# Two-layer transformer forward pass with recurrent, cross, plain and routed attention

A Trainium2 kernel in raw Bass, and a series of changes to it. Each change is traced through the code, then its result is given.

The kernel keeps the residual stream of all eight batches in the SBUF tensor `G.X` and runs one stage after another: weight preparation, recurrent attention, cross attention, a quantised feed-forward, plain attention, a second cross attention, routing, and routed attention in `second_ffn`. Each attention stage gives every engine that it uses its own loop over `NB` batches. TensorE does transposes and matmuls into PSUM banks, VectorE does layernorms, reductions and residual adds, ScalarE does the exponentials, and GpSimd does the reciprocal square roots. Inside a stage semaphores order the engines, with thresholds that grow with the batch index, and `Chain` links VectorE instructions to each other. Between stages `end_stage` clears and frees the semaphores in `held` and then places an all-engine barrier.

## The inputs

The reference program's inputs, by name, type and shape:

~~~text
x: float32 [8, 256, 128]
ctx_1024: float32 [8, 512, 128]
mask_Bx1xSxS2_ik1: int32 [8, 1, 256, 512]
L0_attn_q: float32 [128]
L0_attn_k: float32 [128]
L0_attn_log_decay: float32 [16]
L0_attn_norm_weight: float32 [128]
L0_attn_o_w: float32 [128, 128]
L0_xattn_Wq: float32 [128, 128]
L0_xattn_bq: float32 [128]
L0_xattn_Wk: float32 [128, 128]
L0_xattn_bk: float32 [128]
L0_xattn_Wv: float32 [128, 128]
L0_xattn_bv: float32 [128]
L0_xattn_Wo: float32 [128, 128]
L0_xattn_bo: float32 [128]
L0_ffn_W_in: float32 [128, 512]
L0_ffn_b_in: float32 [512]
L0_ffn_W_out: float32 [512, 128]
L0_ffn_b_out: float32 [128]
L1_attn_w_lhs: float32 [1, 1, 128]
L1_attn_w_rhs: float32 [1, 1, 128]
L1_xattn_wq: float32 [128, 128]
L1_xattn_bq: float32 [128]
L1_xattn_wk: float32 [128, 128]
L1_xattn_bk: float32 [128]
L1_xattn_wv: float32 [128, 128]
L1_xattn_bv: float32 [128]
L1_xattn_wo: float32 [128, 128]
L1_xattn_bo: float32 [128]
L1_ffn_ln_g: float32 [128]
L1_ffn_ln_b: float32 [128]
L1_ffn_w_qkv: float32 [3072, 128]
L1_ffn_w_lo: float32 [128, 1024]
L1_ffn_rt_q: float32 [2, 128]
L1_ffn_rt_kv: float32 [2, 128]
L1_ffn_qnorm_g: float32 [2, 128]
L1_ffn_cnorm_g: float32 [2, 128]
L1_ffn_null_kv: float32 [2, 2, 16, 1, 64]
L1_ffn_w_q: float32 [2, 1024, 128]
L1_ffn_w_kv: float32 [2, 2048, 128]
L1_ffn_w_out: float32 [2, 128, 1024]
~~~

## The kernel

This version passes the check below. Parts that the changes do not touch are left out, as marked.

~~~python
import math
from contextlib import ExitStack
import concourse.bass as bass
from concourse import mybir
F32 = mybir.dt.float32
BF16 = mybir.dt.bfloat16
I32 = mybir.dt.int32
ACT = mybir.ActivationFunctionType
ALU = mybir.AluOpType
AX_X = mybir.AxisListType.X
NB = 8
S = 256
T = S // 128
C = 128
S2 = 512
KC = S2 // 128
NH = 16
DK = C // NH
NP = NH // 2
BIG = 1e30
LN_EPS = 1e-5
FF = 512
FC = FF // 128
ROUND = 12582912.0
Q_PARTS = (0, 0, 1, 0, 2, 1)
K_PARTS = (0, 1, 0, 2, 0, 1)
# ... lines 27 to 29 left out
    def turn(self, b):
        if self.n:
            assert self.n == self.per, (self.sem, self.n)
        self.base, self.n = b * self.per, 0
# ... lines 34 to 38 left out
    def close(self):
        assert self.n == self.per, ("steps per turn", self.sem, self.n, self.per)
PASSED = [None]
def hold(eng, sem, n):
    eng.wait_ge(sem, n)
    eng.sem_inc(PASSED[0], 1)
def flat(ap):
    return ap.rearrange("p a b -> p (a b)")
def layernorm(nc, v, link, xin, xout, st, mv, rs_in, rs, rstd_asked, rstd_ready, turn):
    for t in range(T):
        link(nc.vector.bn_stats(st[:, t, :], xin[:, t, :]), alone=True)
        link(nc.vector.bn_aggr(mv[:, t, :], st[:, t, :]))
    nc.vector.tensor_scalar(rs_in[:, :], mv[:, :, 1], LN_EPS, None, ALU.add).then_inc(rstd_asked, 1)
    v.wait_ge(rstd_ready, turn)
    for t in range(T):
        ins = nc.vector.tensor_scalar(xout[:, t, :], xin[:, t, :], mv[:, t, 0:1], rs[:, t:t + 1],
                                      ALU.subtract, ALU.mult)
        if t < T - 1:
            link(ins)
    return ins
def pool_rsqrt(nc, pool, rs, rs_in, half, rstd_asked, rstd_ready, turn):
    pool.wait_ge(rstd_asked, turn)
    nc.gpsimd.tensor_tensor(rs[:, :], rs_in[:, :], half[:, 0:T], ALU.pow).then_inc(rstd_ready, 1)
def transposes(nc, bank, src, ident):
    for i in range(src.shape[1]):
        ins = nc.tensor.transpose(bank[:, 128 * i:128 * i + 128], src[:, i, :], ident)
    return ins
class StageSemaphores:
    def __init__(self, nc):
        self.nc, self.held = nc, []
    def __call__(self, name):
        self.held.append(self.nc.alloc_semaphore(name=name))
        return self.held[-1]
    def end_stage(self):
        self.nc.clear_and_free_semaphores(self.held)
        self.nc.all_engine_barrier()
        self.held = []
def load_constants(nc, ctx, G):
    sem = lambda n: ctx.enter_context(nc.semaphore(n))
    cin, cast = sem("const_in"), sem("const_cast")
    PASSED[0] = sem("passed")
    with nc.Block() as block:
        @block.sync
        def _(sp):
            sp.dma_start(G.cf[:, :], G.d["const_f32"]).then_inc(cin, 16)
            sp.dma_start(G.cb[:, :], G.d["const_bf16"]).then_inc(cin, 16)
            sp.dma_start(G.X[:, :, :], G.d["x"].rearrange("b (t p) c -> p (b t) c", p=128)).then_inc(cin, 16)
            sp.wait_ge(cin, 48)
        @block.vector
        def _(v):
            nc.vector.memset(G.nhalf[:, :], -0.5).then_inc(cast, 1)
            nc.vector.memset(G.ones_f[:, :], 1.0).then_inc(cast, 1)
            nc.vector.memset(G.ones_b[:, :], 1.0).then_inc(cast, 1)
            v.wait_ge(cast, 3)
def prepare_weights(nc, ctx, G):
# ... lines 94 to 102 left out
    with stack:
        raw = stack.enter_context(nc.sbuf_tensor("w_raw", [128, 96 + 5 , 128], F32))
        qk = stack.enter_context(nc.sbuf_tensor("w_qk", [128, 4], F32))
        ld = stack.enter_context(nc.sbuf_tensor("w_ld", [16, 1], F32))
        wtmp = stack.enter_context(nc.sbuf_tensor("w_tmp", [128, FC, 128], F32))
        win = stack.enter_context(nc.sbuf_tensor("w_ffin", [128, FF], F32))
        wam = stack.enter_context(nc.sbuf_tensor("w_amax", [128, 4, FC], F32))
# ... lines 110 to 112 left out
        with nc.Block() as block:
# ... lines 114 to 160 left out
            def _(pe):
                pe.wait_ge(w_in, n_in())
                for i in range(26):
                    if i >= 8:
                        pe.wait_ge(moved, i - 7)
                    k = min(4, 101 - 4 * i)
                    if i == 25:
                        k = 1
                    transposes(nc, G.bank[i % 8], raw[:, 4 * i:4 * i + k, :], G.ident).then_inc(turned, 1)
                pe.wait_ge(moved, 26)
                transposes(nc, G.bank[0], win[:, :].rearrange("p (k c) -> p k c", c=128), G.ident).then_inc(wi_ps, 1)
                pe.wait_ge(wi_q, 1)
                transposes(nc, G.bank[1], wtmp[:, :, :], G.ident).then_inc(wi_ps2, 1)
                pe.wait_ge(qk_ready, 1)
                nc.tensor.matmul(G.bank[2][:, 0:1], G.headsum, qk[:, 2:3], start=True, stop=True).then_inc(qk_ps, 1)
                nc.tensor.matmul(G.bank[3][:, 0:1], G.headspread, ld[:, :], start=True, stop=True).then_inc(ld_ps, 1)
            @block.scalar
            def _(act):
                act.wait_ge(w_in, n_in())
                gain = {**{i: (i - 8) // 2 for i in range(8, 12)}, **{i: 2 + (i - 12) // 4 for i in range(12, 20)}}
                for i in range(26):
                    act.wait_ge(turned, i + 1)
                    k = 1 if i == 25 else 4
                    if i < 24:
                        dst = flat(G.wt[:, 4 * i:4 * i + k, :])
                    else:
                        dst = flat(G.lt[:, 4 * (i - 24):4 * (i - 24) + k, :])
                    src = G.bank[i % 8][:, 0:128 * k]
                    if i in gain:
                        nc.scalar.activation(dst, src, ACT.Copy, scale=G.v_gain[:, gain[i]:gain[i] + 1]).then_inc(moved, 1)
                    else:
                        nc.scalar.copy(dst, src).then_inc(moved, 1)
                act.wait_ge(ld_ps, 1)
                nc.scalar.activation(qk[:, 3:4], G.bank[3][:, 0:1], ACT.Exp, scale=-1.0).then_inc(e_ready, 1)
            @block.vector
            def _(v):
# ... lines 197 to 215 left out
                v.wait_ge(wi_ps, 1)
                quantise(lambda k: G.bank[0][:, 128 * k:128 * k + 128], lambda k: wtmp[:, k, :]).then_inc(wi_q, 1)
                v.wait_ge(wi_ps2, 1)
                link(nc.vector.tensor_copy(G.wff_in[:, :], G.bank[1][:, :]))
# ... lines 220 to 233 left out
                                w.rearrange("c (p j d) -> c j d p", p=NP, j=2)[:, j]))
                qk_w = flat(G.wt[:, 0:16, :]).rearrange("c (h a d) -> c h a d", a=2, d=32)
                qk_r = flat(G.wrot[:, :, :]).rearrange("c (h a d) -> c h a d", a=2, d=32)
                link(nc.vector.tensor_scalar(qk_r[:, :, 0, :], qk_w[:, :, 1, :], -1.0, None, ALU.mult))
                link(nc.vector.tensor_copy(qk_r[:, :, 1, :], qk_w[:, :, 0, :]))
def recurrent_attention(nc, ctx, G):
    sem = G.sem
    xn_ready, xnT_ps, sq_ready, ms_ps, r_asked, r_ready = (sem(n) for n in
        ("ra_xn_ready", "ra_xnT_ps", "ra_sq_ready", "ra_ms_ps", "ra_r_asked", "ra_r_ready"))
    l_asked, l_ready, chain = sem("ra_l_asked"), sem("ra_l_ready"), sem("ra_chain")
    out_ps = sem("ra_out_ps")
    stack = ExitStack()
    with stack:
        sb = lambda n, s, dt=F32: stack.enter_context(nc.sbuf_tensor("ra_" + n, s, dt))
        xb, xn = sb("xb", [128, T, C]), sb("xn", [128, T, C])
        st, mv, ri, rs = sb("st", [128, T, 6]), sb("mv", [128, T, 2]), sb("ri", [128, T]), sb("rs", [128, T])
        qi, qr = sb("qi", [128, T]), sb("qr", [128, T])
        drive, oT, sq = sb("drive", [128, S]), sb("oT", [128, S]), sb("sq", [128, S])
        with nc.Block() as block:
            @block.vector
            def _(v):
                link = Chain(v, chain, 11)
                with v.Fori(0, NB) as b:
                    link.turn(b)
                    link(nc.vector.tensor_copy(xb[:, :, :], G.X[:, bass.ds(b * T, T), :]))
                    layernorm(nc, v, link, xb, xn, st, mv, ri, rs, l_asked, l_ready, b + 1).then_inc(xn_ready, 1)
                    v.wait_ge(xnT_ps, b + 1)
                    link(nc.vector.tensor_scalar(drive[:, :], G.bank[0][:, 0:S], G.v_qk[:, 0:1], None, ALU.mult))
                    link(nc.vector.tensor_tensor_scan(oT[:, :], G.lam[:, :], drive[:, :], 0.0, ALU.mult, ALU.add))
                    nc.vector.tensor_tensor(sq[:, :], oT[:, :], oT[:, :], ALU.mult).then_inc(sq_ready, 1)
                    v.wait_ge(ms_ps, b + 1)
                    nc.vector.tensor_scalar(qi[:, :], G.bank[1][:, 0:T], 1.0 / C, 1e-6, ALU.mult, ALU.add).then_inc(r_asked, 1)
                    v.wait_ge(r_ready, b + 1)
                    v.wait_ge(out_ps, b + 1)
                    for t in range(T):
                        link(nc.vector.scalar_tensor_tensor(out=xb[:, t, :], in0=G.bank[2][:, 128 * t:128 * t + 128],
                                                            scalar=qr[:, t:t + 1], in1=xb[:, t, :],
                                                            op0=ALU.mult, op1=ALU.add), alone=True)
                    link(nc.vector.tensor_copy(G.X[:, bass.ds(b * T, T), :], xb[:, :, :]))
                link.close()
            @block.gpsimd
            def _(pool):
                with pool.Fori(0, NB) as b:
                    pool_rsqrt(nc, pool, rs, ri, G.nhalf, l_asked, l_ready, b + 1)
                    pool_rsqrt(nc, pool, qr, qi, G.nhalf, r_asked, r_ready, b + 1)
            @block.tensor
            def _(pe):
                with pe.Fori(0, NB) as b:
                    pe.wait_ge(xn_ready, b + 1)
                    transposes(nc, G.bank[0], xn, G.ident).then_inc(xnT_ps, 1)
                    pe.wait_ge(sq_ready, b + 1)
                    for t in range(T):
                        ins = nc.tensor.matmul(G.bank[1][:, t:t + 1], sq[:, 128 * t:128 * t + 128], G.ones_f[:, 0:1],
                                               start=True, stop=True)
                    ins.then_inc(ms_ps, 1)
                    for t in range(T):
                        ins = nc.tensor.matmul(G.bank[2][:, 128 * t:128 * t + 128], oT[:, 128 * t:128 * t + 128],
                                               G.lt[:, 0, :], start=True, stop=True)
                    ins.then_inc(out_ps, 1)
def cross_attention(nc, ctx, G, layer, masked):
    sem = lambda n: G.sem(f"x{layer}_{n}")
    xn_ready, xnT_ps, xnT_ready, ctx_in, ctxT_ps, ctxT_ready = (sem(n) for n in
        ("xn_ready", "xnT_ps", "xnT_ready", "ctx_in", "ctxT_ps", "ctxT_ready"))
    mask_in, maskq_ready, maskT_ps, maskT_ready = (sem(n) for n in ("mask_in", "maskq_ready", "maskT_ps", "maskT_ready"))
    qk_ps, v_ps, v_ready, split_ready, stack_in = (sem(n) for n in ("qk_ps", "v_ps", "v_ready", "split_ready", "stack_in"))
    max_ps, max_done, mxT_ps, negm_ready, negm_in = (sem(n) for n in ("max_ps", "max_done", "mxT_ps", "negm_ready", "negm_in"))
    sc_ps, exp_done, pv_done, on_ready, oT_ps, oT_ready, out_ps = (sem(n) for n in
# ... lines 301 to 307 left out
    SCALE = float(DK) ** -0.5
    STEPS = NP * (KC // 2)
    stack = ExitStack()
    with stack:
        sb = lambda n, s, dt=F32: stack.enter_context(nc.sbuf_tensor(f"x{layer}_" + n, s, dt))
# ... lines 313 to 317 left out
        QS, KS = sb("QS", [128, NP, S], BF16), sb("KS", [128, NP, S2], BF16)
        va = sb("va", [128, KC, NH, DK + 1])
        mx, negm = sb("mx", [128, T, NH]), sb("negm", [NH, S], BF16)
        P = [sb(f"P{i}", [128, 2, 2, S]) for i in range(3)]
# ... lines 322 to 325 left out
        O = G.bank[7][:, 0:T * NH * (DK + 1)].rearrange("p (t h e) -> p t h e", t=T, e=DK + 1)
        with nc.Block() as block:
# ... lines 328 to 346 left out
            @block.gpsimd
            def _(pool):
                with pool.Fori(0, NB) as b:
                    pool_rsqrt(nc, pool, rs, ri, G.nhalf, l_asked, l_ready, b + 1)
# ... lines 351 to 409 left out
            def _(act):
                act.wait_ge(vset, 3)
                with act.Fori(0, NB) as b:
                    act.wait_ge(ctxT_ps, b + 1)
                    nc.scalar.copy(cxT[:, :], G.bank[1][:, :]).then_inc(ctxT_ready, 1)
                    act.wait_ge(v_ps, b + 1)
                    nc.scalar.copy(va[:, :, :, 0:DK], G.bank[5][:, :].rearrange("p (k h e) -> p k h e", k=KC, e=DK)).then_inc(v_ready, 1)
                    for s in range(STEPS):
                        act.wait_ge(sc_ps, b * STEPS + (s + 1))
                        if s >= 3:
                            act.wait_ge(pv_done, b * STEPS + (s - 2))
                        for i in range(2):
                            nc.scalar.activation(flat(P[s % 3][:, i, :, :]), G.bank[2 * (s % 3) + i][:, :], ACT.Exp,
                                                 scale=SCALE).then_inc(exp_done, 1)
            @block.tensor
            def _(pe):
                pe.wait_ge(vset, 3)
                with pe.Fori(0, NB) as b:
# ... lines 428 to 441 left out
                    pe.wait_ge(xnT_ready, b + 1)
                    nc.tensor.matmul(G.bank[3][:, 0:S], G.wqk[:, layer, 0, :], xnT[:, :], start=True, stop=True).then_inc(qk_ps, 1)
                    for k in range(KC):
                        at = slice(128 * k, 128 * k + 128)
# ... lines 446 to 495 left out
                    pe.wait_ge(on_ready, b + 1)
                    transposes(nc, G.bank[6], on, G.ident).then_inc(oT_ps, 1)
                    pe.wait_ge(oT_ready, b + 1)
                    for t in range(T):
                        at = slice(128 * t, 128 * t + 128)
                        nc.tensor.matmul(G.bank[0][:, at], oT[:, at], Wo, start=True, stop=False)
                        ins = nc.tensor.matmul(G.bank[0][:, at], G.ones_f[0:1, 0:128], bo, start=False, stop=True)
                    ins.then_inc(out_ps, 1)
def first_ffn(nc, ctx, G):
    sem = lambda n: G.sem("ff_" + n)
    l_asked, l_ready, xn_ready, xnT_ps, chain = sem("l_asked"), sem("l_ready"), sem("xn_ready"), sem("xnT_ps"), sem("chain")
    am_asked, am_ready, xq_ready, hid_ps, hid_ready = (sem(n) for n in ("am_asked", "am_ready", "xq_ready", "hid_ps", "hid_ready"))
    scaled, hm_asked, hm_ready, hq_ready, out_ps, chain2, chain3 = (sem(n) for n in
        ("scaled", "hm_asked", "hm_ready", "hq_ready", "out_ps", "chain2", "chain3"))
    stack = ExitStack()
    with stack:
        sb = lambda n, s, dt=F32: stack.enter_context(nc.sbuf_tensor("ff_" + n, s, dt))
# ... lines 513 to 515 left out
        H = sb("H", [128, NB, FC, S])
# ... lines 517 to 527 left out
        with nc.Block() as block:
            @block.vector
            def _(v):
                link = Chain(v, chain, 8)
                with v.Fori(0, NB) as b:
                    link.turn(b)
                    link(nc.vector.tensor_copy(xb[:, :, :], G.X[:, bass.ds(b * T, T), :]))
                    layernorm(nc, v, link, xb, xn, st, mv, ri, rs, l_asked, l_ready, b + 1).then_inc(xn_ready, 1)
                    hold(v, xnT_ps, b + 1)
                    link(nc.vector.tensor_copy(xT[:, bass.ds(b * S, S)], G.bank[0][:, 0:S]))
# ... lines 538 to 546 left out
                with v.Fori(0, NB) as b:
                    link2.turn(b)
                    quantise(link2, xq[:, :], xT[:, bass.ds(b * S, S)], 0).then_inc(xq_ready, 1)
                    for i in range(2):
                        v.wait_ge(hid_ready, b * 2 + (i + 1))
# ... lines 552 to 561 left out
                with v.Fori(0, NB) as b:
                    link3.turn(b)
                    quantise(link3, hq[:, :, :], H[:, bass.ds(b, 1), :, :].rearrange("p a k s -> p (a k) s"), 1).then_inc(hq_ready, 1)
                    v.wait_ge(out_ps, b + 1)
                    link3(nc.vector.tensor_tensor(flat(xb[:, :, :]), flat(G.X[:, bass.ds(b * T, T), :]), G.bank[6][:, 0:S], ALU.add), alone=True)
# ... lines 567 to 569 left out
            def _(pool):
                with pool.Fori(0, NB) as b:
                    pool_rsqrt(nc, pool, rs, ri, G.nhalf, l_asked, l_ready, b + 1)
                pool.wait_ge(am_asked, 1)
                nc.gpsimd.partition_all_reduce(amx[:, 0:1], am1[:, 1:2], 128, bass.bass_isa.ReduceOp.max).then_inc(am_ready, 1)
                pool.wait_ge(hm_asked, 1)
                nc.gpsimd.partition_all_reduce(amx[:, 1:2], am1[:, 1:2], 128, bass.bass_isa.ReduceOp.max).then_inc(hm_ready, 1)
            @block.scalar
            def _(act):
                with act.Fori(0, NB) as b:
                    for i in range(2):
                        act.wait_ge(hid_ps, b * 2 + (i + 1))
                        for k in range(2 * i, 2 * i + 2):
                            ins = nc.scalar.activation(hb[:, k, :], G.bank[1 + i][:, S * (k % 2):S * (k % 2) + S], ACT.Gelu,
                                                       bias=G.v_bin[:, k:k + 1])
                        ins.then_inc(hid_ready, 1)
# ... lines 586 to 605 left out
def plain_attention(nc, ctx, G):
# ... lines 607 to 611 left out
    with stack:
        sb = lambda n, s, dt=F32: stack.enter_context(nc.sbuf_tensor("pa_" + n, s, dt))
# ... lines 614 to 616 left out
        with nc.Block() as block:
            @block.vector
            def _(v):
                link = Chain(v, chain, 10)
                with v.Fori(0, NB) as b:
                    link.turn(b)
                    link(nc.vector.tensor_copy(xb[:, :, :], G.X[:, bass.ds(b * T, T), :]))
                    layernorm(nc, v, link, xb, xn, st, mv, ri, rs, l_asked, l_ready, b + 1).then_inc(xn_ready, 1)
                    v.wait_ge(xnT_ps, b + 1)
                    nc.vector.tensor_scalar(rhs[:, :], G.bank[0][:, 0:S], G.v_wl[:, 1:2], None, ALU.mult).then_inc(xnT_ready, 1)
# ... lines 627 to 639 left out
            @block.gpsimd
            def _(pool):
                with pool.Fori(0, NB) as b:
                    pool_rsqrt(nc, pool, rs, ri, G.nhalf, l_asked, l_ready, b + 1)
            @block.scalar
            def _(act):
                with act.Fori(0, NB) as b:
                    act.wait_ge(max_ready, b + 1)
                    for t in range(T):
                        nc.scalar.activation(P[:, t, :], G.bank[1][:, S * t:S * t + S], ACT.Exp, bias=nm[:, t:t + 1],
                                             accum_out=rsum[:, t:t + 1]).then_inc(p_ready, 1)
            @block.tensor
            def _(pe):
                with pe.Fori(0, NB) as b:
                    pe.wait_ge(xn_ready, b + 1)
                    transposes(nc, G.bank[0], xn, G.ident).then_inc(xnT_ps, 1)
                    pe.wait_ge(xnT_ready, b + 1)
                    pe.wait_ge(lhs_ready, b + 1)
# ... lines 658 to 672 left out
def route(nc, ctx, G):
    sem = lambda n: G.sem("rt_" + n)
    x_ready, xT_ps, xT_ready, s_ps, s_done, rows_in = (sem(n) for n in ("x_ready", "xT_ps", "xT_ready", "s_ps", "s_done", "rows_in"))
    chain, chain2, bias_ready, exp_done, ln_done, aset, t_ready = (sem(n) for n in
        ("chain", "chain2", "bias_ready", "exp_done", "ln_done", "aset", "t_ready"))
    sel_ready, selT_ps, ksel_in, ksel_ready = sem("sel_ready"), sem("selT_ps"), sem("ksel_in"), sem("ksel_ready")
    l_asked, l_ready, y_kept = sem("l_asked"), sem("l_ready"), sem("y_kept")
    R, N, NQW = 80, 192, 64
    K_Q, K_KV = 32, 128
    EPS = [max(4.0 * 0.7 ** i, 0.03) for i in range(20)]
    LAST = max(4.0 * 0.7 ** 20, 0.03)
    stack = ExitStack()
    with stack:
        sb = lambda n, s, dt=F32: stack.enter_context(nc.sbuf_tensor("rt_" + n, s, dt))
        xb, y, xT = sb("xb", [128, T, C]), sb("y", [128, T, C]), sb("xT", [128, S])
        st, mv, ri, rs = sb("st", [128, T, 6]), sb("mv", [128, T, 2]), sb("ri", [128, T]), sb("rs", [128, T])
        RQ, RK = sb("RQ", [4, NB, S - 64]), sb("RK", [4, NB, S - 64])
        s, t, e = sb("s", [R, N]), sb("t", [R, N]), sb("e", [R, N])
        logk, smax, na, M, mb, sm, L, kk = (sb(n, [R, 1]) for n in ("logk", "smax", "na", "M", "mb", "sm", "L", "kk"))
        sc, w, top, thr, cnt = sb("sc", [R, N]), sb("w", [R, N]), sb("top", [R, 16, 8]), sb("thr", [R, 1]), sb("cnt", [R, 1])
        gt, eq, cum, sel, selb = sb("gt", [R, N]), sb("eq", [R, N]), sb("cum", [R, N]), sb("sel", [R, N]), sb("selb", [R, N], BF16)
        with nc.Block() as block:
            @block.sync
            def _(sp):
                sp.wait_ge(s_done, 2 * NB)
                sp.wait_ge(aset, 5)
                for g in range(2):
                    sp.dma_start(s[24 * g:24 * g + 24, 0:NQW], RQ[g:g + 1, :, :]).then_inc(rows_in, 16)
                    sp.dma_start(s[64 + 8 * g:72 + 8 * g, :], RK[2 + g:3 + g, :, :]).then_inc(rows_in, 16)
                sp.wait_ge(sel_ready, 1)
                for g in range(2):
                    sp.dma_start(G.ksel[0:1, g, :, 1:N + 1], selb[64 + 8 * g:72 + 8 * g, :]).then_inc(ksel_in, 16)
                sp.wait_ge(ksel_in, 32)
            @block.gpsimd
            def _(pool):
                with pool.Fori(0, NB) as b:
                    pool_rsqrt(nc, pool, rs, ri, G.nhalf, l_asked, l_ready, b + 1)
            @block.tensor
            def _(pe):
                with pe.Fori(0, NB) as b:
                    pe.wait_ge(x_ready, b + 1)
                    transposes(nc, G.bank[0], y, G.ident).then_inc(xT_ps, 1)
                    pe.wait_ge(xT_ready, b + 1)
                    nc.tensor.matmul(G.bank[1][0:4, 0:S], G.rt[:, :], xT[:, :], start=True, stop=True).then_inc(s_ps, 1)
                pe.wait_ge(sel_ready, 1)
                nc.tensor.transpose(G.bank[2][0:NQW, 0:R], sel[:, 0:NQW], G.ident[0:R, 0:R]).then_inc(selT_ps, 1)
            @block.scalar
            def _(act):
                for i in range(1, 21):
                    act.wait_ge(bias_ready, i)
                    eps = EPS[i] if i < 20 else LAST
                    if i < 20:
                        nc.scalar.activation(e[:, :], t[:, :], ACT.Exp, bias=mb[:, :], scale=1.0 / eps, accum_out=sm[:, :]).then_inc(exp_done, 1)
                        act.wait_ge(exp_done, i)
                        nc.scalar.activation(L[:, :], sm[:, :], ACT.Ln).then_inc(ln_done, 1)
                    else:
                        nc.scalar.activation(sc[:, :], t[:, :], ACT.Exp, scale=1.0 / eps).then_inc(exp_done, 1)
            @block.vector
            def _(v):
                nc.vector.memset(s[:, 0:NQW], 0.0).then_inc(aset, 1)
                nc.vector.memset(s[:, NQW:N], -BIG).then_inc(aset, 1)
                nc.vector.memset(logk[0:64, :], math.log(K_Q * 9 / 8)).then_inc(aset, 1)
                nc.vector.memset(logk[64:R, :], math.log(K_KV * 9 / 8)).then_inc(aset, 1)
                nc.vector.memset(G.ksel[:, :, :, 0:1], 0.0).then_inc(aset, 1)
                link = Chain(v, chain2, 6)
                with v.Fori(0, NB) as b:
                    link.turn(b)
                    link(nc.vector.tensor_copy(xb[:, :, :], G.X[:, bass.ds(b * T, T), :]))
                    layernorm(nc, v, link, xb, y, st, mv, ri, rs, l_asked, l_ready, b + 1).then_inc(x_ready, 1)
                    hold(v, x_ready, b + 1)
                    nc.vector.tensor_copy(G.Y[:, bass.ds(b * T, T), :], y[:, :, :]).then_inc(y_kept, 1)
                    v.wait_ge(xT_ps, b + 1)
                    nc.vector.tensor_copy(xT[:, :], G.bank[0][:, 0:S]).then_inc(xT_ready, 1)
                    hold(v, s_ps, b + 1)
                    for dst, at in ((RQ, NQW), (RK, 0)):
                        nc.vector.tensor_copy(dst[:, bass.ds(b, 1), :].rearrange("p a s -> p (a s)"),
                                              G.bank[1][0:4, at:at + N]).then_inc(s_done, 1)
                link.close()
                link = Chain(v, chain, 10 ** 6)
                v.wait_ge(y_kept, NB)
                v.wait_ge(rows_in, 64)
                link(nc.vector.tensor_reduce(smax[:, :], s[:, :], AX_X, ALU.max))
                link(nc.vector.memset(na[0:64, :], EPS[0] * (math.log(NQW) - math.log(K_Q * 9 / 8))))
                link(nc.vector.memset(na[64:R, :], EPS[0] * (math.log(N) - math.log(K_KV * 9 / 8))))
                for i in range(1, 20):
                    eps = EPS[i]
                    link(nc.vector.tensor_scalar(t[:, :], s[:, :], na[:, :], None, ALU.min))
                    link(nc.vector.tensor_tensor(M[:, :], smax[:, :], na[:, :], ALU.min))
                    nc.vector.tensor_scalar(mb[:, :], M[:, :], -1.0 / eps, None, ALU.mult).then_inc(bias_ready, 1)
                    v.wait_ge(ln_done, i)
                    link(nc.vector.tensor_scalar(L[:, :], L[:, :], logk[:, :], eps, ALU.subtract, ALU.mult))
                    link(nc.vector.tensor_tensor(na[:, :], L[:, :], M[:, :], ALU.add))
                nc.vector.tensor_scalar(t[:, :], s[:, :], na[:, :], 0.0, ALU.subtract, ALU.min).then_inc(bias_ready, 1)
                v.wait_ge(exp_done, 20)
                link(nc.vector.scalar_tensor_tensor(out=sc[:, :], in0=sc[:, :], scalar=2.0 ** -126, in1=sc[:, :],
                                                    op0=ALU.is_ge, op1=ALU.mult))
                src = sc
                for r in range(16):
                    link(nc.vector.max(top[:, r, :], src[:, :]))
                    if r < 15:
                        link(nc.vector.match_replace(w[:, :], top[:, r, :], src[:, :], -1.0))
                    src = w
# ... lines 775 to 783 left out
                link(nc.vector.tensor_scalar(cum[:, :], cum[:, :], cnt[:, :], None, ALU.is_le))
                link(nc.vector.tensor_tensor(eq[:, :], eq[:, :], cum[:, :], ALU.mult))
                link(nc.vector.tensor_tensor(sel[:, :], gt[:, :], eq[:, :], ALU.add))
                nc.vector.tensor_scalar(selb[:, :], sel[:, :], 1.0, BIG, ALU.subtract, ALU.mult).then_inc(sel_ready, 1)
                v.wait_ge(selT_ps, 1)
                link(nc.vector.memset(G.rcount[:, :, :], 1.0))
                link(nc.vector.memset(G.selq[:, :, :, :], 0.0))
                sT = G.bank[2][0:NQW, 0:48].rearrange("n (g b w) -> n g b w", g=2, w=3)
                for wi, (p0, ti) in enumerate(((0, 0), (64, 0), (0, 1))):
                    link(nc.vector.tensor_copy(G.selq[p0:p0 + 64, ti, :, :], sT[:, :, :, wi]))
                for wi, (p0, ti) in enumerate(((64, 0), (0, 1), (64, 1))):
                    for g in range(2):
                        link(nc.vector.tensor_tensor(G.rcount[p0:p0 + 64, ti, :], G.rcount[p0:p0 + 64, ti, :], sT[:, g, :, wi], ALU.add))
                link(nc.vector.reciprocal(G.rcount[:, :, :], G.rcount[:, :, :]))
def second_ffn(nc, ctx, G):
# ... lines 799 to 806 left out
    D, W = 64, 64
    NA = 3
    GR = 4
    QN = (S, 192, 192)
    KN = (S, 193, 193)
    KB = (128, 65, 65)
    QB = (128, 64, 64)
    TILES = (((0, 128, 0, 128), (128, 128, 64, 192)),) + (((0, 128, 0, 129), (128, 64, 0, 193)),) * 2
    PROJ = (20, 12, 12)
    EVAC = (4, 12, 12)
# ... lines 817 to 821 left out
    with stack:
        sb = lambda n, s, dt=F32: stack.enter_context(nc.sbuf_tensor("sf_" + n, s, dt))
# ... lines 824 to 828 left out
        Q, K, V = sb("Q", [128, NP, S]), sb("K", [128, NP, S]), sb("V", [128, T, NH, D + 1])
        mx, negm, mrow = sb("mx", [128, T, 2, NP]), sb("negm", [NH, S], BF16), sb("mrow", [1, 2, NP, S], BF16)
        ksel = sb("ksel", [1, 2, 193], BF16)
        P = [sb(f"P{i}", [128, 2, 384]) for i in range(4)]
# ... lines 833 to 835 left out
        O = [G.bank[6 + t][:, 0:4 * (D + 1)].rearrange("p (h e) -> p h e", e=D + 1) for t in range(T)]
# ... lines 837 to 841 left out
        with nc.Block() as block:
            @block.sync
            def _(sp):
                with sp.Fori(0, NB) as b:
                    for a in range(NA):
                        sp.wait_ge(negm_ready, b * NA + (a + 1))
                        sp.dma_start(mrow[0:1, :, :, :], negm[:, :]).then_inc(negm_in, 16)
                    hold(sp, negm_in, b * (16 * NA) + 16 * NA)
            @block.gpsimd
            def _(pool):
                with pool.Fori(0, NB) as b:
                    pool_rsqrt(nc, pool, rs, ri, G.nhalf, l_asked, l_ready, b + 1)
                    pool_rsqrt(nc, pool, qr, qi, G.nhalf, q_asked, q_ready, b + 1)
                    for i in range(16):
                        pool.wait_ge(rot_done, b * 16 + (i + 1))
                        dst = (Q if i < 8 else K)[:, i % 8, :]
                        nc.gpsimd.tensor_tensor(dst, tmp[i % 2][:, 0, :], tmp[i % 2][:, 1, :], ALU.add).then_inc(add_done, 1)
            @block.vector
            def _(v):
                nc.vector.memset(xhT[:, 0:1], 0.0).then_inc(fset, 1)
                nc.vector.memset(V[:, :, :, D:D + 1], 1.0).then_inc(fset, 1)
                nc.vector.memset(oT[1][:, :, 0:W], 0.0).then_inc(fset, 1)
                nc.vector.memset(negm[:, :], 0.0).then_inc(fset, 1)
                v.wait_ge(fset, 4)
                link = Chain(v, chain, 55)
                with v.Fori(0, NB) as b:
                    link.turn(b)
                    link(nc.vector.tensor_copy(xb[:, :, :], G.Y[:, bass.ds(b * T, T), :]), alone=True)
                    nc.vector.tensor_copy(ksel[:, :, :], G.ksel[:, :, bass.ds(b, 1), :].rearrange("p g a n -> p (g a) n")).then_inc(ksel_ready, 1)
                    link(layernorm(nc, v, link, xb, xn, st, mv, ri, rs, l_asked, l_ready, b + 1))
                    link(nc.vector.tensor_tensor(qi[:, :], mv[:, :, 0], mv[:, :, 0], ALU.mult))
                    link(nc.vector.tensor_tensor(qi[:, :], qi[:, :], mv[:, :, 1], ALU.add))
                    nc.vector.tensor_scalar(qi[:, :], qi[:, :], 1e-24 / C, None, ALU.max).then_inc(q_asked, 1)
                    v.wait_ge(q_ready, b + 1)
                    for t in range(T):
                        ins = nc.vector.tensor_scalar(xh[:, t, :], xb[:, t, :], qr[:, t:t + 1], None, ALU.mult)
                        ins.then_inc(x_ready, 1)
                    v.wait_ge(xT_ps, b + 1)
                    nc.vector.tensor_scalar(xnT[:, :], G.bank[0][:, 0:S], G.v_lng[:, :], G.v_lnb[:, :], ALU.mult, ALU.add).then_inc(xT_ready, 1)
                    nc.vector.tensor_copy(xhT[:, 1:1 + S], G.bank[0][:, S:2 * S]).then_inc(xT_ready, 1)
                    for a in range(NA):
# ... lines 883 to 889 left out
                        for s_ in range(8):
                            t, u = s_ // GR, s_ % GR
                            _, nq, _, nk = TILES[a][t]
                            v.wait_ge(max_ps, b * (8 * NA) + (8 * a + s_ + 1))
                            nc.vector.tensor_reduce(mx[0:nq, t, :, 2 * u:2 * u + 2],
                                                    pair(s_)[0:nq, :, 0:2 * nk].rearrange("p j (c k) -> p j c k", c=2),
                                                    AX_X, ALU.max).then_inc(max_done, 1)
                        v.wait_ge(mxT_ps, b * NA + (a + 1))
                        nc.vector.tensor_scalar(negm[:, 0:QN[a]], G.bank[6][0:NH, 0:QN[a]], -1.0, None, ALU.mult).then_inc(negm_ready, 1)
                        for u in range(GR):
                            v.wait_ge(pv_ps, b * (NA * GR) + (a * GR + u + 1))
                            for t in range(T):
                                nq = TILES[a][t][1]
# ... lines 903 to 905 left out
                                nc.vector.tensor_tensor(on[0:nq, t, 4 * u:4 * u + 4, :], O[t][0:nq, :, 0:D],
                                                        rsum[0:nq, t, :].unsqueeze(2).broadcast_to([nq, 4, D]), ALU.mult).then_inc(on_done, 1)
                        v.wait_ge(out_ps, b * NA + (a + 1))
                        src = G.bank[4][:, 0:S]
                        if a == 0:
                            link(nc.vector.tensor_copy(flat(acc[:, :, :]), src))
                            link(nc.vector.tensor_copy(selq_b[:, :, :], G.selq[:, :, :, bass.ds(b, 1)].rearrange("p t g a -> p t (g a)")))
                            ins = nc.vector.tensor_copy(cnt_b[:, :], G.rcount[:, :, bass.ds(b, 1)].rearrange("p t a -> p (t a)"))
                        else:
                            ins = nc.vector.tensor_tensor(flat(acc[:, :, :]), flat(acc[:, :, :]), src, ALU.add)
                        ins.then_inc(acc_done, 1)
                    hold(v, acc_done, b * NA + NA)
                    link(nc.vector.tensor_copy(xb[:, :, :], G.X[:, bass.ds(b * T, T), :]))
                    for t in range(T):
                        link(nc.vector.scalar_tensor_tensor(out=xb[:, t, :], in0=acc[:, t, :], scalar=cnt_b[:, t:t + 1],
                                                            in1=xb[:, t, :], op0=ALU.mult, op1=ALU.add), alone=True)
                    link(nc.vector.tensor_copy(G.X[:, bass.ds(b * T, T), :], xb[:, :, :]))
                link.close()
            @block.scalar
            def _(act):
                act.wait_ge(fset, 4)
                with act.Fori(0, NB) as b:
                    for a in range(NA):
# ... lines 929 to 949 left out
                        for s_ in range(2 * GR):
                            u, part = s_ // 2, s_ % 2
                            act.wait_ge(sc_ps, b * (8 * NA) + (8 * a + s_ + 1))
                            if s_ >= 4:
                                act.wait_ge(pv_ps, b * (GR * NA) + (GR * a + s_ // 2 - 1))
                            n = 384 if part == 0 else 256
                            rows = 128 if part == 0 else KB[a]
                            nc.scalar.activation(P[s_ % 4][0:rows, :, 0:n], pair(s_)[0:rows, :, 0:n], ACT.Exp,
                                                 scale=0.125).then_inc(exp_done, 1)
                        for r in range(4):
                            act.wait_ge(tr_ps, b * (4 * NA) + (4 * a + r + 1))
                            if a == 0:
                                dst = oT[0][:, 2 * r:2 * r + 2, :]
# ... lines 963 to 967 left out
            def _(pe):
                pe.wait_ge(fset, 4)
                wt = lambda i, n=1: flat(G.wt[:, i:i + n, :])
                with pe.Fori(0, NB) as b:
                    pe.wait_ge(x_ready, b * T + T)
                    transposes(nc, G.bank[0], xn, G.ident)
                    for t in range(T):
                        ins = nc.tensor.transpose(G.bank[0][:, S + 128 * t:S + 128 * t + 128], xh[:, t, :], G.ident)
                    ins.then_inc(xT_ps, 1)
                    pe.wait_ge(xT_ready, b * 2 + 2)
                    for a in range(NA):
# ... lines 979 to 1038 left out
                        for s_ in range(2 * GR + 2):
# ... lines 1040 to 1060 left out
                            if s_ >= 3 and s_ % 2 == 1:
                                u = (s_ - 3) // 2
                                pe.wait_ge(exp_done, b * (8 * NA) + (8 * a + 2 * u + 2))
                                if u >= 1:
                                    pe.wait_ge(on_done, b * (NA * GR * T) + T * (a * GR + u))
                                PA, PB = P[(2 * u) % 4], P[(2 * u + 1) % 4]
                                kb = KB[a]
                                for c in range(2):
                                    for j in range(2):
                                        h, slot = 2 * (2 * u + c) + j, 2 * c + j
                                        VA, VB = V[:, 0, h, :], V[0:kb, 1, h, :]
# ... lines 1072 to 1084 left out
                                ins.then_inc(pv_ps, 1)
                        pe.wait_ge(on_done, b * (NA * GR * T) + T * GR * (a + 1))
                        for r in range(4):
                            for c in range(2):
# ... lines 1089 to 1094 left out
                            ins.then_inc(tr_ps, 1)
                        pe.wait_ge(tr_done, b * (4 * NA) + 4 * (a + 1))
                        w0 = (24, 80, 88)[a]
                        for t in range(T):
# ... lines 1099 to 1102 left out
def store(nc, ctx, G):
    out_done = ctx.enter_context(nc.semaphore("out_done"))
    with nc.Block() as block:
        @block.sync
        def _(sp):
            sp.dma_start(G.out.rearrange("b (t p) c -> p (b t) c", p=128), G.X[:, :, :]).then_inc(out_done, 16)
            sp.wait_ge(out_done, 16)
class Names:
    pass
STAGES = 6
def build(nc, d, out):
    with ExitStack() as ctx:
        G = Names()
        G.d, G.out = d, out
        G.sem = StageSemaphores(nc)
        sb = lambda n, s, dt=F32: ctx.enter_context(nc.sbuf_tensor(n, s, dt))
        G.PS = ctx.enter_context(nc.psum_tensor("PS", [128, 8, 512], F32))
# ... lines 1120 to 1122 left out
        G.cf = sb("const_f", list(d["const_f32"].shape))
        G.cb = sb("const_b", list(d["const_bf16"].shape), BF16)
        G.ident, G.headsum, G.cos, G.sin = G.cf[:, 0:128], G.cf[:, 128:256], G.cf[:, 256:512], G.cf[:, 512:768]
        G.headspread = G.cf[0:16, 768:896]
        G.ident_b = G.cb[:, 0:128]
        G.X = sb("X", [128, NB * T, C])
        G.Y = sb("Y", [128, NB * T, C])
        G.nhalf, G.ones_f, G.ones_b = sb("nhalf", [128, 64]), sb("ones_f", [128, 256]), sb("ones_b", [128, 512], BF16)
        G.lin = {n: sb("w_" + n, [128, 128]) for n in ("L0_xattn_Wq", "L0_xattn_Wk", "L0_xattn_Wv", "L0_xattn_Wo")}
        G.lt = sb("w_turned5", [128, 5, 128])
        G.wt = sb("w_turned96", [128, 96, 128])
        G.wrot = sb("w_rot", [128, 16, 128])
        G.wqk = sb("w_qk_perm", [128, 2, 2, 128])
# ... lines 1136 to 1138 left out
        G.v_bqk = sb("v_bqk", [128, 2, 2])
        G.rows = sb("rows", [1, 5, 128])
        G.nullk, G.nullv = sb("nullk", [128, 2, 8]), sb("nullv", [1, 2, NH, 64])
        G.lam = sb("lam", [128, S])
        load_constants(nc, ctx, G)
        prepare_weights(nc, ctx, G)
        G.sem.end_stage()
        if STAGES >= 1:
            recurrent_attention(nc, ctx, G)
            G.sem.end_stage()
        if STAGES >= 2:
            cross_attention(nc, ctx, G, 0, True)
            G.sem.end_stage()
        if STAGES >= 3:
            first_ffn(nc, ctx, G)
            G.sem.end_stage()
        if STAGES >= 4:
            plain_attention(nc, ctx, G)
            G.sem.end_stage()
        if STAGES >= 5:
            cross_attention(nc, ctx, G, 1, False)
            G.sem.end_stage()
        if STAGES >= 6:
            route(nc, ctx, G)
            G.sem.end_stage()
            second_ffn(nc, ctx, G)
            G.sem.end_stage()
        store(nc, ctx, G)
_INS = ['x', 'ctx_1024', 'mask_Bx1xSxS2_ik1', 'L0_attn_q', 'L0_attn_k', 'L0_attn_log_decay', 'L0_attn_norm_weight', 'L0_attn_o_w', 'L0_xattn_Wq', 'L0_xattn_bq', 'L0_xattn_Wk', 'L0_xattn_bk', 'L0_xattn_Wv', 'L0_xattn_bv', 'L0_xattn_Wo', 'L0_xattn_bo', 'L0_ffn_W_in', 'L0_ffn_b_in', 'L0_ffn_W_out', 'L0_ffn_b_out', 'L1_attn_w_lhs', 'L1_attn_w_rhs', 'L1_xattn_wq', 'L1_xattn_bq', 'L1_xattn_wk', 'L1_xattn_bk', 'L1_xattn_wv', 'L1_xattn_bv', 'L1_xattn_wo', 'L1_xattn_bo', 'L1_ffn_ln_g', 'L1_ffn_ln_b', 'L1_ffn_w_qkv', 'L1_ffn_w_lo', 'L1_ffn_rt_q', 'L1_ffn_rt_kv', 'L1_ffn_qnorm_g', 'L1_ffn_cnorm_g', 'L1_ffn_null_kv', 'L1_ffn_w_q', 'L1_ffn_w_kv', 'L1_ffn_w_out']
_OUTS = [((8, 256, 128), 'float32')]
def constants():
    import numpy as np
    import ml_dtypes
# ... lines 1172 to 1181 left out
    W = 64
# ... lines 1183 to 1198 left out
def kernel(**inputs):
# ... lines 1200 to 1207 left out
    for name, a in data.items():
        arrays[f"in_{name}_dram"] = a
        d[name] = nc.dram_tensor(f"in_{name}_dram", a.shape, _mybir.dt.from_np(a.dtype), kind="ExternalInput").ap()
    shape, dtype = _OUTS[0]
    out = nc.dram_tensor("out_0_dram", shape, _mybir.dt.from_np(_np.dtype(dtype)), kind="ExternalOutput").ap()
# ... lines 1213 to 1216 left out
~~~

## The check

Each version is built for the chip and then run in the instruction-level simulator with its race detector on. The run must end, and the outputs must be finite and agree with the reference within bounds. A version can fail by a data race (a PSUM bank conflict among them), a semaphore race, a deadlock, NaN or inf, wrong values, a read of memory that it has not written, or a refusal by the build. The simulator fills memory that was never written with NaN and refuses most reads of bytes that still belong to an earlier tile.

## Change 1, to the kernel above

~~~diff
--- before.py
+++ after.py
@@ -237,7 +237,7 @@
                 link(nc.vector.tensor_scalar(qk_r[:, :, 0, :], qk_w[:, :, 1, :], -1.0, None, ALU.mult))
                 link(nc.vector.tensor_copy(qk_r[:, :, 1, :], qk_w[:, :, 0, :]))
 def recurrent_attention(nc, ctx, G):
-    sem = G.sem
+    sem = lambda n: ctx.enter_context(nc.semaphore(n))
     xn_ready, xnT_ps, sq_ready, ms_ps, r_asked, r_ready = (sem(n) for n in
         ("ra_xn_ready", "ra_xnT_ps", "ra_sq_ready", "ra_ms_ps", "ra_r_asked", "ra_r_ready"))
     l_asked, l_ready, chain = sem("ra_l_asked"), sem("ra_l_ready"), sem("ra_chain")
@@ -291,7 +291,7 @@
                                                G.lt[:, 0, :], start=True, stop=True)
                     ins.then_inc(out_ps, 1)
 def cross_attention(nc, ctx, G, layer, masked):
-    sem = lambda n: G.sem(f"x{layer}_{n}")
+    sem = lambda n: ctx.enter_context(nc.semaphore(f"x{layer}_{n}"))
     xn_ready, xnT_ps, xnT_ready, ctx_in, ctxT_ps, ctxT_ready = (sem(n) for n in
         ("xn_ready", "xnT_ps", "xnT_ready", "ctx_in", "ctxT_ps", "ctxT_ready"))
     mask_in, maskq_ready, maskT_ps, maskT_ready = (sem(n) for n in ("mask_in", "maskq_ready", "maskT_ps", "maskT_ready"))
~~~

The change makes `recurrent_attention` and `cross_attention` enter their semaphores on `ctx`, held until `build` ends, instead of taking them from `G.sem`. Two things are to be checked: whether the semaphores of both `cross_attention` calls and of `recurrent_attention` fit the pool together with those of every later stage, and whether `end_stage` still separates the stages when its `held` list lacks theirs.

`recurrent_attention` asks `sem` for 10 names: six in its first tuple, then `l_asked`, `l_ready`, `chain` and `out_ps`. The printed lines of `cross_attention` use 30: tuples of 6, 4, 5, 5 and 7, plus `l_asked`, `l_ready` and `vset`. Its two calls pass layers 0 and 1, so `f"x{layer}_{n}"` makes two distinct sets, 60 in all by the printed lines. `load_constants` holds 3 more on `ctx`. Of the later stages, the printed lines of `second_ffn` use the most, 25. The sum is 98. The Trainium skill's page "Trainium Architecture — The Big Picture" gives 256 hardware semaphores per NeuronCore, of which some are reserved, so the pool has room.

`end_stage` calls `self.nc.clear_and_free_semaphores(self.held)` and then `self.nc.all_engine_barrier()`. For these stages `held` is empty, so nothing is cleared, but the barrier does not depend on the list and still separates the stages. The uncleared semaphores keep their final counts, `xn_ready` 8 for instance. They stay allocated until `build` ends, so no later stage receives one, and each threshold such as `b + 1` counts on a semaphore of its own call.

Verdict: it passes the check.

Result: the version passed the check.

## Change 2, to the kernel above

~~~diff
--- before.py
+++ after.py
@@ -676,7 +676,6 @@
     chain, chain2, bias_ready, exp_done, ln_done, aset, t_ready = (sem(n) for n in
         ("chain", "chain2", "bias_ready", "exp_done", "ln_done", "aset", "t_ready"))
     sel_ready, selT_ps, ksel_in, ksel_ready = sem("sel_ready"), sem("selT_ps"), sem("ksel_in"), sem("ksel_ready")
-    l_asked, l_ready, y_kept = sem("l_asked"), sem("l_ready"), sem("y_kept")
     R, N, NQW = 80, 192, 64
     K_Q, K_KV = 32, 128
     EPS = [max(4.0 * 0.7 ** i, 0.03) for i in range(20)]
@@ -684,8 +683,7 @@
     stack = ExitStack()
     with stack:
         sb = lambda n, s, dt=F32: stack.enter_context(nc.sbuf_tensor("rt_" + n, s, dt))
-        xb, y, xT = sb("xb", [128, T, C]), sb("y", [128, T, C]), sb("xT", [128, S])
-        st, mv, ri, rs = sb("st", [128, T, 6]), sb("mv", [128, T, 2]), sb("ri", [128, T]), sb("rs", [128, T])
+        xb, xT = sb("xb", [128, T, C]), sb("xT", [128, S])
         RQ, RK = sb("RQ", [4, NB, S - 64]), sb("RK", [4, NB, S - 64])
         s, t, e = sb("s", [R, N]), sb("t", [R, N]), sb("e", [R, N])
         logk, smax, na, M, mb, sm, L, kk = (sb(n, [R, 1]) for n in ("logk", "smax", "na", "M", "mb", "sm", "L", "kk"))
@@ -703,15 +701,11 @@
                 for g in range(2):
                     sp.dma_start(G.ksel[0:1, g, :, 1:N + 1], selb[64 + 8 * g:72 + 8 * g, :]).then_inc(ksel_in, 16)
                 sp.wait_ge(ksel_in, 32)
-            @block.gpsimd
-            def _(pool):
-                with pool.Fori(0, NB) as b:
-                    pool_rsqrt(nc, pool, rs, ri, G.nhalf, l_asked, l_ready, b + 1)
             @block.tensor
             def _(pe):
                 with pe.Fori(0, NB) as b:
                     pe.wait_ge(x_ready, b + 1)
-                    transposes(nc, G.bank[0], y, G.ident).then_inc(xT_ps, 1)
+                    transposes(nc, G.bank[0], xb, G.ident).then_inc(xT_ps, 1)
                     pe.wait_ge(xT_ready, b + 1)
                     nc.tensor.matmul(G.bank[1][0:4, 0:S], G.rt[:, :], xT[:, :], start=True, stop=True).then_inc(s_ps, 1)
                 pe.wait_ge(sel_ready, 1)
@@ -734,22 +728,15 @@
                 nc.vector.memset(logk[0:64, :], math.log(K_Q * 9 / 8)).then_inc(aset, 1)
                 nc.vector.memset(logk[64:R, :], math.log(K_KV * 9 / 8)).then_inc(aset, 1)
                 nc.vector.memset(G.ksel[:, :, :, 0:1], 0.0).then_inc(aset, 1)
-                link = Chain(v, chain2, 6)
                 with v.Fori(0, NB) as b:
-                    link.turn(b)
-                    link(nc.vector.tensor_copy(xb[:, :, :], G.X[:, bass.ds(b * T, T), :]))
-                    layernorm(nc, v, link, xb, y, st, mv, ri, rs, l_asked, l_ready, b + 1).then_inc(x_ready, 1)
-                    hold(v, x_ready, b + 1)
-                    nc.vector.tensor_copy(G.Y[:, bass.ds(b * T, T), :], y[:, :, :]).then_inc(y_kept, 1)
+                    nc.vector.tensor_copy(xb[:, :, :], G.X[:, bass.ds(b * T, T), :]).then_inc(x_ready, 1)
                     v.wait_ge(xT_ps, b + 1)
                     nc.vector.tensor_copy(xT[:, :], G.bank[0][:, 0:S]).then_inc(xT_ready, 1)
                     hold(v, s_ps, b + 1)
                     for dst, at in ((RQ, NQW), (RK, 0)):
                         nc.vector.tensor_copy(dst[:, bass.ds(b, 1), :].rearrange("p a s -> p (a s)"),
                                               G.bank[1][0:4, at:at + N]).then_inc(s_done, 1)
-                link.close()
                 link = Chain(v, chain, 10 ** 6)
-                v.wait_ge(y_kept, NB)
                 v.wait_ge(rows_in, 64)
                 link(nc.vector.tensor_reduce(smax[:, :], s[:, :], AX_X, ALU.max))
                 link(nc.vector.memset(na[0:64, :], EPS[0] * (math.log(NQW) - math.log(K_Q * 9 / 8))))
@@ -764,8 +751,6 @@
                     link(nc.vector.tensor_tensor(na[:, :], L[:, :], M[:, :], ALU.add))
                 nc.vector.tensor_scalar(t[:, :], s[:, :], na[:, :], 0.0, ALU.subtract, ALU.min).then_inc(bias_ready, 1)
                 v.wait_ge(exp_done, 20)
-                link(nc.vector.scalar_tensor_tensor(out=sc[:, :], in0=sc[:, :], scalar=2.0 ** -126, in1=sc[:, :],
-                                                    op0=ALU.is_ge, op1=ALU.mult))
                 src = sc
                 for r in range(16):
                     link(nc.vector.max(top[:, r, :], src[:, :]))
@@ -863,10 +848,10 @@
                 nc.vector.memset(oT[1][:, :, 0:W], 0.0).then_inc(fset, 1)
                 nc.vector.memset(negm[:, :], 0.0).then_inc(fset, 1)
                 v.wait_ge(fset, 4)
-                link = Chain(v, chain, 55)
+                link = Chain(v, chain, 54)
                 with v.Fori(0, NB) as b:
                     link.turn(b)
-                    link(nc.vector.tensor_copy(xb[:, :, :], G.Y[:, bass.ds(b * T, T), :]), alone=True)
+                    link(nc.vector.tensor_copy(xb[:, :, :], G.X[:, bass.ds(b * T, T), :]), alone=True)
                     nc.vector.tensor_copy(ksel[:, :, :], G.ksel[:, :, bass.ds(b, 1), :].rearrange("p g a n -> p (g a) n")).then_inc(ksel_ready, 1)
                     link(layernorm(nc, v, link, xb, xn, st, mv, ri, rs, l_asked, l_ready, b + 1))
                     link(nc.vector.tensor_tensor(qi[:, :], mv[:, :, 0], mv[:, :, 0], ALU.mult))
@@ -914,8 +899,7 @@
                         else:
                             ins = nc.vector.tensor_tensor(flat(acc[:, :, :]), flat(acc[:, :, :]), src, ALU.add)
                         ins.then_inc(acc_done, 1)
-                    hold(v, acc_done, b * NA + NA)
-                    link(nc.vector.tensor_copy(xb[:, :, :], G.X[:, bass.ds(b * T, T), :]))
+                    v.wait_ge(acc_done, b * NA + NA)
                     for t in range(T):
                         link(nc.vector.scalar_tensor_tensor(out=xb[:, t, :], in0=acc[:, t, :], scalar=cnt_b[:, t:t + 1],
                                                             in1=xb[:, t, :], op0=ALU.mult, op1=ALU.add), alone=True)
@@ -1126,7 +1110,6 @@
         G.headspread = G.cf[0:16, 768:896]
         G.ident_b = G.cb[:, 0:128]
         G.X = sb("X", [128, NB * T, C])
-        G.Y = sb("Y", [128, NB * T, C])
         G.nhalf, G.ones_f, G.ones_b = sb("nhalf", [128, 64]), sb("ones_f", [128, 256]), sb("ones_b", [128, 512], BF16)
         G.lin = {n: sb("w_" + n, [128, 128]) for n in ("L0_xattn_Wq", "L0_xattn_Wk", "L0_xattn_Wv", "L0_xattn_Wo")}
         G.lt = sb("w_turned5", [128, 5, 128])
~~~

The change drops `G.Y` and the layernorm in `route`, feeds `route` and `second_ffn` from `G.X`, keeps `xb` for the residual, and removes the `2.0 ** -126` step on `sc`. Two things are to be checked: whether un-normalised `G.X` gives the scores and inputs that the reference expects, and whether `max` and `match_replace` select the same entries from unflushed `sc`.

In the version it starts from, `layernorm(nc, v, link, xb, y, ...)` writes `y = (x - mean) * rs` per token, TensorE multiplies the transposed `y` by `G.rt`, and `G.Y` carries `y` to `second_ffn`. The changed `route` transposes `xb`, a plain copy of `G.X`, the residual stream that earlier stages added to. A token's score becomes its old score divided by its own `rs`, plus its own mean times a column sum of `G.rt`. Both terms vary by token, so the order within a row of `s` changes, while `EPS` (4.0 down to 0.03) and `logk` stay fixed. Other tokens are chosen for the 32 of 64 and the 128 of 192, which alters `sel`, `G.selq`, `G.rcount` and `G.ksel`. In `second_ffn`, `xh` now keeps each token's mean, since `qi` is mean squared plus variance.

The removed step zeroed only entries of `sc` below `2.0 ** -126`. Those rank under every larger entry, so only a row whose selection reaches that deep can differ.

The first place decides. A token that enters or leaves the query selection changes its `cnt_b`, and with it its whole `acc` term in the residual add, so the output is wrong.

Verdict: it gives wrong values.

Result: the version gave wrong values.

~~~text
output 0 (8, 256, 128): relative error 3.037e-01 (under 2e-2 is asked for); farthest at (7, 239, 52): 8.46049976348877 for -1.5084617137908936
~~~

## Change 3, to the kernel above

~~~diff
--- before.py
+++ after.py
@@ -764,8 +764,6 @@
                     link(nc.vector.tensor_tensor(na[:, :], L[:, :], M[:, :], ALU.add))
                 nc.vector.tensor_scalar(t[:, :], s[:, :], na[:, :], 0.0, ALU.subtract, ALU.min).then_inc(bias_ready, 1)
                 v.wait_ge(exp_done, 20)
-                link(nc.vector.scalar_tensor_tensor(out=sc[:, :], in0=sc[:, :], scalar=2.0 ** -126, in1=sc[:, :],
-                                                    op0=ALU.is_ge, op1=ALU.mult))
                 src = sc
                 for r in range(16):
                     link(nc.vector.max(top[:, r, :], src[:, :]))
@@ -787,7 +785,6 @@
                 nc.vector.tensor_scalar(selb[:, :], sel[:, :], 1.0, BIG, ALU.subtract, ALU.mult).then_inc(sel_ready, 1)
                 v.wait_ge(selT_ps, 1)
                 link(nc.vector.memset(G.rcount[:, :, :], 1.0))
-                link(nc.vector.memset(G.selq[:, :, :, :], 0.0))
                 sT = G.bank[2][0:NQW, 0:48].rearrange("n (g b w) -> n g b w", g=2, w=3)
                 for wi, (p0, ti) in enumerate(((0, 0), (64, 0), (0, 1))):
                     link(nc.vector.tensor_copy(G.selq[p0:p0 + 64, ti, :, :], sT[:, :, :, wi]))
~~~

The change removes the `2.0 ** -126` step on `sc` and the zeroing `memset` of `G.selq` in `route`. Two things are to be checked: whether `max` and `match_replace` make the same selection from `sc` with its smallest values kept, and whether the three copies from `sT` write every element of `G.selq` that the `selq_b` copy in `second_ffn` reads.

ScalarE writes `sc` in its last activation, and `v.wait_ge(exp_done, 20)` orders that write before `max`, with or without the removed step. That step replaced entries below `2.0 ** -126` by 0. `match_replace` marks taken entries with -1.0, still under every exponential. The ranking can differ only in a row whose selection reaches entries that small. Every byte of `sc` is written either way, so this place leaves no unwritten memory.

The three copies into `G.selq` use `((0, 0), (64, 0), (0, 1))` as `(p0, ti)`, each covering `p0:p0 + 64`. They write partitions 0 to 63 and 64 to 127 for `ti` 0, and partitions 0 to 63 for `ti` 1. Partitions 64 to 127 with `ti` 1 are never a destination: 64 partitions times 2 groups times 8 batches. Only `nc.vector.memset(G.selq[:, :, :, :], 0.0)` wrote them.

In `second_ffn`, at `a == 0` of the first batch, `selq_b[:, :, :]` is copied from `G.selq[:, :, :, bass.ds(b, 1)]`, which spans all 128 partitions and both `ti`. That read takes in the unwritten quarter of `G.selq`.

Verdict: it reads memory that it has not written, or goes out of bounds.

Result: the version read memory that it had not written, or went out of bounds.

~~~text
RuntimeError: Attempt to read data for sbuf tensor selq (id: 7) accessed memory that's partially uninitialized
~~~

## Change 4, to the kernel above

~~~diff
--- before.py
+++ after.py
@@ -747,9 +747,7 @@
                     for dst, at in ((RQ, NQW), (RK, 0)):
                         nc.vector.tensor_copy(dst[:, bass.ds(b, 1), :].rearrange("p a s -> p (a s)"),
                                               G.bank[1][0:4, at:at + N]).then_inc(s_done, 1)
-                link.close()
                 link = Chain(v, chain, 10 ** 6)
-                v.wait_ge(y_kept, NB)
                 v.wait_ge(rows_in, 64)
                 link(nc.vector.tensor_reduce(smax[:, :], s[:, :], AX_X, ALU.max))
                 link(nc.vector.memset(na[0:64, :], EPS[0] * (math.log(NQW) - math.log(K_Q * 9 / 8))))
~~~

The change removes `link.close()` and `v.wait_ge(y_kept, NB)` after the per-batch loop in `route`. Two things are to be checked: whether the copies into `G.Y` are known complete before `second_ffn` reads `G.Y`, and whether every increment of `y_kept` is ordered before `end_stage` clears that semaphore.

`close` is one Python `assert`, so removing it emits nothing. The eight copies into `G.Y` and their reader, `xb` in `second_ffn`, are all VectorE instructions. After the loop VectorE runs `memset(na[0:64, :], ...)` and then `memset(na[64:R, :], ...)`, each through `link`. `link` makes VectorE wait for the first memset, which it issued after the copies, so the second memset starts after all eight copies are complete, long before `second_ffn` begins.

The `y_kept` increments sit on those copies. The skill's page "PSUM — Partial Sum Buffer" states that engine-attached updates fire on completion, and that the VectorE queue is strict FIFO. The instruction that raises `sel_ready` comes after the second memset, so all 8 increments precede it. TensorE raises `selT_ps` only after `sel_ready`, and VectorE waits for it. `end_stage` clears `selT_ps` and `y_kept` in one call, which must already follow that wait. No increment arrives after the clear.

Verdict: it passes the check.

Result: the version passed the check.

## Change 5, to the kernel above

~~~diff
--- before.py
+++ after.py
@@ -291,7 +291,7 @@
                                                G.lt[:, 0, :], start=True, stop=True)
                     ins.then_inc(out_ps, 1)
 def cross_attention(nc, ctx, G, layer, masked):
-    sem = lambda n: G.sem(f"x{layer}_{n}")
+    sem = lambda n: ctx.enter_context(nc.semaphore(f"x{layer}_{n}"))
     xn_ready, xnT_ps, xnT_ready, ctx_in, ctxT_ps, ctxT_ready = (sem(n) for n in
         ("xn_ready", "xnT_ps", "xnT_ready", "ctx_in", "ctxT_ps", "ctxT_ready"))
     mask_in, maskq_ready, maskT_ps, maskT_ready = (sem(n) for n in ("mask_in", "maskq_ready", "maskT_ps", "maskT_ready"))
@@ -502,7 +502,7 @@
                         ins = nc.tensor.matmul(G.bank[0][:, at], G.ones_f[0:1, 0:128], bo, start=False, stop=True)
                     ins.then_inc(out_ps, 1)
 def first_ffn(nc, ctx, G):
-    sem = lambda n: G.sem("ff_" + n)
+    sem = lambda n: ctx.enter_context(nc.semaphore("ff_" + n))
     l_asked, l_ready, xn_ready, xnT_ps, chain = sem("l_asked"), sem("l_ready"), sem("xn_ready"), sem("xnT_ps"), sem("chain")
     am_asked, am_ready, xq_ready, hid_ps, hid_ready = (sem(n) for n in ("am_asked", "am_ready", "xq_ready", "hid_ps", "hid_ready"))
     scaled, hm_asked, hm_ready, hq_ready, out_ps, chain2, chain3 = (sem(n) for n in
~~~

The change makes `cross_attention` and `first_ffn` enter their semaphores on `ctx`, held until `build` ends, instead of taking them from `G.sem`. Two things are to be checked: whether `end_stage` still closes those stages correctly when its `held` list lacks their semaphores, and whether the semaphores of both `cross_attention` calls and `first_ffn` fit the pool beside those of `route` and `second_ffn`.

`end_stage` has three lines: the clear of `self.held`, `self.nc.all_engine_barrier()`, and `self.held = []`. After `cross_attention` and `first_ffn` the list is empty, so the clear has nothing to do, while the barrier is emitted all the same. It still stands between one stage's use of `G.X` and the banks and the next stage's use. The semaphores of these stages stay at their final counts, such as 16 for `hid_ready` after 8 batches of 2. Nothing waits on them again: `x0_`, `x1_` and `ff_` name separate sets, and a semaphore held on `ctx` is not handed out before `build` ends.

The printed lines of `cross_attention` use 30 semaphores, 27 from its tuples plus `l_asked`, `l_ready` and `vset`, so the two calls hold 60 by the printed lines. `first_ffn` takes 5, 5 and 7, which is 17, and `load_constants` holds 3. Beside those 80, `route` takes 20 and frees them before `second_ffn`, whose printed lines use 25. By these counts the peak is 105, against the 256 on the core, of which some are reserved.

Verdict: it passes the check.

Result: the version passed the check.
